# State-space mixer layer with gated norm, quantised context product and expert feed-forward

A Trainium2 kernel in Tile, and a series of changes to it. Each change is traced through the code, then its result is given.

The kernel normalises 512 tokens, then walks through 64 channel tiles in 8 groups as a three-stage pipeline: in each step `z` is projected, `z1` is convolved, gated and given its decay matrices, and `z2` joins `pair`, whose tiles `heads` and `gated` turn into outputs. TensorE does projections, transposes and products into eight PSUM banks, where the tags `misc`, `py`, `po` and `seed` have one bank each and `ps_proj` has four. ScalarE applies activations and copies out of PSUM, VectorE does the scans, convolutions and combinations, and GpSimd does sums in SBUF. Most projections and output products use seven half-size products in place of eight. Semaphores are generated from the tracked reads and writes, and a tile waits for a slot of its tag until an earlier tile's accesses are over.

## The inputs

The reference program's inputs, by name, type and shape:

~~~text
x: float32 [2, 256, 512]
ctx_4096: float32 [2, 512, 512]
L0_attn_norm_w: float32 [512]
L0_attn_in_proj_w: float32 [18560, 512]
L0_attn_conv_w: float32 [10240, 4]
L0_attn_conv_b: float32 [10240]
L0_attn_dt_bias: float32 [128]
L0_attn_A_log: float32 [128]
L0_attn_Dp: float32 [128]
L0_attn_gnorm_w: float32 [8192]
L0_attn_out_proj_w: float32 [512, 8192]
L0_xattn_x1_scale: float32 [1]
L0_xattn_x1_zp: float32 [1]
L0_xattn_x2_scale: float32 [1]
L0_xattn_x2_zp: float32 [1]
L0_ffn_W: float32 [512, 512]
L0_ffn_b: float32 [512]
L0_ffn_A: float32 [512, 32]
L0_ffn_Bmat: float32 [32, 512]
L0_ffn_LiMEs: float32 [8, 32]
~~~

## The kernel

This version passes the check below. Parts that the changes do not touch are left out, as marked.

~~~python
from contextlib import ExitStack
import concourse.bass as bass
import concourse.tile as tile
from concourse import bass_isa, mybir
from concourse._compat import with_exitstack
F32 = mybir.dt.float32
AF = mybir.ActivationFunctionType
ALU = mybir.AluOpType
AX = mybir.AxisListType
PSUM = bass.MemoryType.PSUM
P = 128
NB = 2
NT = 4
T = NT * P
S = T // NB
D = 512
KD = D // P
NG = 8
GJ = 8
HD = 64
DI = NG * GJ * P
NE = 8
RANK = 32
NA = T // 2
NR = T + NB * P
WARMUP = 20
ROUND = 12582912.0
GATE0, HID0, B0, C0, DT0 = 0, 64, 128, 136, 144
def power(nc, pool, var, n, name):
    r0 = pool.tile([P, n], F32, tag="rs_r0", name=f"r0_{name}")
    ex = pool.tile([P, n], F32, tag="rs_ex", name=f"ex_{name}")
    nc.gpsimd.memset(ex[:], -0.5)
    nc.gpsimd.tensor_tensor(r0[:], var, ex[:], ALU.pow)
    return r0
def newton(engine, pool, out, r0, var, n, name):
    t0 = pool.tile([P, n], F32, tag="rs_t0", name=f"t0_{name}")
    engine.tensor_tensor(t0[:], r0[:], r0[:], ALU.mult)
    engine.tensor_tensor(t0[:], t0[:], var, ALU.mult)
    engine.tensor_scalar(t0[:], t0[:], -0.5, 1.5, ALU.mult, ALU.add)
    engine.tensor_tensor(out, r0[:], t0[:], ALU.mult)
# ... lines 41 to 66 left out
):
# ... lines 68 to 70 left out
    const = ctx.enter_context(tc.tile_pool(name="const", bufs=1))
    wpool = ctx.enter_context(tc.tile_pool(name="weights", bufs=4))
    small = ctx.enter_context(tc.tile_pool(name="small", bufs=2))
    acc = const.tile([P, NT, D], F32, name="acc")
# ... lines 75 to 77 left out
    ones = const.tile([P, P], F32, name="ones")
    ramp = const.tile([P, P], F32, name="ramp")
    ident = const.tile([P, P], F32, name="ident")
    nw = const.tile([P, KD], F32, name="nw")
    nc.sync.dma_start(out=nw[:], in_=norm_w)
    dtb = const.tile([P, 1], F32, name="dtb")
    alog = const.tile([P, 1], F32, name="alog")
    cw = const.tile([P, 80, 4], F32, name="cw")
    cb = const.tile([P, 80], F32, name="cb")
    ncw = const.tile([P, NG, 4], F32, name="ncw")
    gw = const.tile([P, NG * GJ], F32, name="gw")
    dsk = const.tile([P, NG * GJ], F32, name="dsk")
    sc = const.tile([P, 4], F32, name="sc")
    rsc = const.tile([P, 4], F32, name="rsc")
    hT = const.tile([P, KD, T], F32, name="hT")
    dt = const.tile([P, NT, P], F32, name="dt")
    dram = ctx.enter_context(tc.tile_pool(name="scratch", bufs=1, space=bass.MemoryType.DRAM))
    decays = dram.tile([P, NR], F32, name="decays")
    kvq = dram.tile([NB * 2, P, 2, D], F32, name="kvq")
    main = ctx.enter_context(ExitStack())
    ps_y = main.enter_context(tc.tile_pool(name="ps_y", bufs=1, space=PSUM))
    ps_misc = main.enter_context(tc.tile_pool(name="ps_misc", bufs=1, space=PSUM))
    ps_seed = main.enter_context(tc.tile_pool(name="ps_seed", bufs=1, space=PSUM))
    ps_out = main.enter_context(tc.tile_pool(name="ps_out", bufs=1, space=PSUM))
    pool = main.enter_context(tc.tile_pool(name="main", bufs=2))
    proj = ctx.enter_context(ExitStack())
    ps_proj = proj.enter_context(tc.tile_pool(name="ps_proj", bufs=2, space=PSUM))
    seed = ps_seed.tile([P, T], F32, tag="seed", name="seed")
    nc.vector.memset(ones[:], 1.0)
    nc.vector.tensor_tensor_scan(ramp[:], ones[:], ones[:], 0.0, ALU.mult, ALU.add)
    rowno = ps_misc.tile([P, P], F32, tag="misc", name="rowno")
    nc.tensor.matmul(rowno[:], ramp[0:1, :], ones[0:1, :], start=True, stop=True)
    nc.vector.tensor_tensor(ident[:], rowno[:], ramp[:], ALU.is_equal)
    warmup = ps_out.tile([P, P], F32, tag="po", name="warmup")
    for n in range(WARMUP):
        nc.tensor.matmul(warmup[:], ones[:], ones[:], start=True, stop=True)
    with ExitStack() as first:
        pro = first.enter_context(tc.tile_pool(name="pro", bufs=1))
        wdt = pool.tile([P, KD, P], F32, tag="conv", name="wdt")
# ... lines 117 to 119 left out
        mv = small.tile([P, NT, 2], F32, name="mv", bufs=1)
        for t in range(NT):
            st = pro.tile([P, 6], F32, tag="st", name=f"st_{t}", bufs=2)
            nc.vector.bn_stats(st[:], acc[:, t, :])
            nc.vector.bn_aggr(mv[:, t, :], st[:])
        both = pro.tile([P, NT], F32, name="both")
        nc.vector.tensor_scalar(both[:], mv[:, :, 1], 1.0 + 1e-5, 1e-10, ALU.mult, ALU.add)
        rboth = pro.tile([P, NT], F32, name="rboth")
        r0 = pro.tile([P, NT], F32, name="r0_both")
# ... lines 129 to 131 left out
        xh = [wpool.tile([P, 2, D], F32, tag="w", name=f"xh_{n}") for n in range(2)]
        pts = []
        for b in range(NB):
            for t in range(2):
                tt = 2 * b + t
                nc.vector.tensor_scalar(
                    xh[b][:, t, :], acc[:, tt, :], mv[:, tt, 0:1], rboth[:, tt : tt + 1], ALU.subtract, ALU.mult
                )
            if b == 0:
                halves = [
                    ps.tile([P, 2, S], F32, tag=tag, name=f"pt_0_{tag}")[:]
                    for ps, tag in ((ps_misc, "misc"), (ps_y, "py"))
                ]
            else:
                halves = [
                    ps_proj.tile([P, 2, S], F32, tag=tag, name=f"pt_1_{tag}")[:] for tag in "xy"
                ]
            pts.append(halves)
            for k in range(KD):
                for t in range(2):
                    nc.tensor.transpose(
                        halves[k // 2][:, k % 2, t * P : (t + 1) * P], xh[b][:, t, k * P : (k + 1) * P], ident[:]
                    )
        pdt = ps_out.tile([P, T], F32, tag="po", name="pdt")
        for b in range(NB):
            batch = slice(b * S, (b + 1) * S)
            nc.vector.tensor_tensor(
                hT[:, 0:2, batch], pts[b][0], nw[:, 0:2].unsqueeze(2).to_broadcast([P, 2, S]), ALU.mult
            )
            for k in range(2, KD):
                nc.scalar.mul(hT[:, k, batch], pts[b][1][:, k - 2, :], nw[:, k : k + 1])
            for k in range(KD):
                nc.tensor.matmul(pdt[:, batch], wdt[:, k, :], hT[:, k, batch], start=(k == 0), stop=(k == KD - 1))
        nega = pro.tile([P, 1], F32, name="nega")
        nc.scalar.activation(nega[:], alog[:], AF.Exp)
        nc.vector.tensor_scalar(nega[:], nega[:], -1.0, None, ALU.mult)
        soft0, soft1, soft2 = (
            wpool.tile([P, 4 * T], F32, tag="wo", name=f"soft_{n}", bufs=3) for n in range(3)
# ... lines 170 to 176 left out
        nc.scalar.activation(lg, u, AF.Ln)
        nc.vector.scalar_tensor_tensor(u, u, 1.0, e, ALU.subtract, ALU.subtract)
        nc.vector.tensor_tensor(v, v, u, ALU.subtract)
        nc.vector.tensor_tensor(dth, v, lg, ALU.add)
        nc.scalar.activation(within, dth, AF.Exp, scale=nega[:])
        zeros = pro.tile([P, P], F32, name="zeros")
# ... lines 183 to 195 left out
    def dt_by_tokens():
        ptd = ps_y.tile([P, NT, P], F32, tag="py", name="ptd")
        for t in range(NT):
            nc.tensor.transpose(ptd[:, t, :], dth[:, t * P : (t + 1) * P], ident[:])
        nc.vector.tensor_copy(dt[:], ptd[:])
    res = {}
    def residual(n):
        if n == 0:
            res["var"] = small.tile([P, NT], F32, name="vare", bufs=1)
            nc.vector.tensor_scalar(res["var"][:], mv[:, :, 1], 1e-5, None, ALU.add)
            res["r0"] = power(nc, small, res["var"][:], NT, "l0")
        elif n == 1:
            res["rstd"] = small.tile([P, NT], F32, name="rstd_l0", bufs=1)
            newton(nc.gpsimd, small, res["rstd"][:], res["r0"], res["var"][:], NT, "l0")
        else:
            t = n - 2
            x1 = pool.tile([P, D], F32, tag="conv", name=f"x1_{t}")
            nc.vector.tensor_scalar(
                x1[:], acc[:, t, :], mv[:, t, 0:1], res["rstd"][:, t : t + 1], ALU.subtract, ALU.mult
            )
            nc.gpsimd.tensor_tensor(acc[:, t, :], acc[:, t, :], x1[:], ALU.add)
    def quantise(n):
        b, m = divmod(n, 2)
        w = wpool.tile([P, 2, D], F32, tag="w", name=f"kvin_{n}")
# ... lines 220 to 225 left out
        nc.vector.tensor_scalar(w[:], w[:], 255.0, ROUND, ALU.min, ALU.add)
        nc.vector.tensor_scalar(w[:], w[:], ROUND, sc[:, 3:4], ALU.subtract, ALU.subtract)
        nc.sync.dma_start(out=kvq[n], in_=w[:])
        yield
# ... lines 230 to 233 left out
    hs = const.tile([P, 4, KD // 2, S], F32, name="hs")
    t1, t2, t3, t4 = (hs[:, n] for n in range(4))
    def sum_inputs():
        nc.gpsimd.tensor_tensor(t1, h00, h01, ALU.subtract)
        nc.gpsimd.tensor_tensor(t2, h11, t1, ALU.add)
        nc.gpsimd.tensor_tensor(t3, h11, h01, ALU.subtract)
        nc.gpsimd.tensor_tensor(t4, t2, h10, ALU.subtract)
    def project(pp, w):
        for k in range(KD):
            nc.tensor.matmul(pp, w[:, k, :], hT[:, k, :], start=(k == 0), stop=(k == KD - 1))
    def multiply(out, w, h, clear=False):
        for k in range(KD // 2):
            nc.tensor.matmul(out, w[:, k, :], h[:, k, :], start=clear and k == 0, stop=(k == KD // 2 - 1), skip_group_check=True)
    def by_batch(ap):
        return ap.rearrange("p (b s) -> p b s", b=NB)
    class Conv:
        def __init__(self, dst, pvs, w, c, name):
            self.dst, self.w = dst, w
            self.a = pool.tile([P, T], F32, tag="conv", name=f"conv_{name}")
            av, n = by_batch(self.a[:]), NB // len(pvs)
            self.parts = [(av[:, i * n : (i + 1) * n], pv) for i, pv in enumerate(pvs)]
            for a, pv in self.parts:
                nc.scalar.activation(a, pv, AF.Identity, bias=cb[:, c : c + 1], scale=w[:, 3:4])
        def finish(self):
            for d in range(1, 4):
                for a, pv in self.parts:
                    nc.vector.scalar_tensor_tensor(
                        a[:, :, d:], pv[:, :, : S - d], self.w[:, 3 - d : 4 - d], a[:, :, d:], ALU.mult, ALU.add
                    )
            nc.scalar.activation(self.dst, self.a[:], AF.Silu)
    class Tile:
        def __init__(self, c):
            self.c, self.name, self.plain = c, f"{c}", c <= GJ
            self.rows = HID0 + c, GATE0 + c
            self.lT, self.mT = [], []
    class State:
        def __init__(self, g):
            self.g, self.name, self.plain = g, f"bc_{g}", g <= 1
            self.rows = B0 + g, C0 + g
    def load(z):
        z.w = wpool.tile([P, 2, KD, P], F32, tag="w", name=f"w_{z.name}")
        for n, r in enumerate(z.rows):
            nc.sync.dma_start(out=z.w[:, n], in_=in_w[r])
        if isinstance(z, Tile):
            z.dec = load_decays(z.c)
    def sum_weights(z):
        if not z.plain:
            a11, a12, a21, a22 = (z.w[:, r, h, :] for r in range(2) for h in (lo, hi))
            s = pool.tile([P, 3, KD // 2, P], F32, tag="ws", name=f"ws_{z.name}")
            s1, s2, s4 = (s[:, n] for n in range(3))
            s3 = a21
            nc.gpsimd.tensor_tensor(s1, a21, a22, ALU.add)
            nc.gpsimd.tensor_tensor(s2, s1, a11, ALU.add)
            nc.gpsimd.tensor_tensor(s3, a21, a11, ALU.add)
            nc.gpsimd.tensor_tensor(s4, s2, a12, ALU.add)
            z.a11, z.a12, z.a22, z.s1, z.s2, z.s3, z.s4 = a11, a12, a22, s1, s2, s3, s4
    def begin(z):
        if isinstance(z, State) and z.plain:
            c = ps_out.tile([P, T], F32, tag="po", name=f"c_{z.g}")
            if z.g == 0:
                b = ps_misc.tile([P, T], F32, tag="misc", name="b_0")
            else:
                b = ps_proj.tile([P, T], F32, tag="x", name=f"b_{z.g}")
            z.xy = b[:], c[:]
        else:
            z.xy = [ps_proj.tile([P, T], F32, tag=n, name=f"{n}_{z.name}")[:] for n in "xy"]
        if z.plain:
            for n in range(2):
                project(z.xy[n], z.w[:, n])
            return
        z.h0, z.h1, z.g0, z.all = (z.xy[n][:, half] for n in range(2) for half in (slice(0, S), slice(S, T)))
        multiply(z.g0, z.s3, t3, clear=True)
        multiply(z.all, z.s2, t2)
        multiply(z.h0, z.a11, h00, clear=True)
        multiply(z.h1, z.s1, t1)
    def copy_first(z):
        if not z.plain:
            z.first = pool.tile([P, 2, S], F32, tag="first", name=f"first_{z.name}", bufs=1)
            nc.scalar.copy(z.first[:, 1], z.g0)
            nc.scalar.copy(z.first[:, 0], z.h0)
    def sum_begun(z):
        if not z.plain:
            z.g1 = pool.tile([P, S], F32, tag="g1", name=f"g1_{z.name}")[:]
            u = pool.tile([P, S], F32, tag="u", name=f"u_{z.name}", bufs=1)
            nc.vector.tensor_tensor(u[:], z.all, z.first[:, 0], ALU.subtract)
            nc.vector.tensor_tensor(z.h1, z.h1, u[:], ALU.subtract)
            nc.vector.tensor_tensor(z.g1, z.h1, z.first[:, 1], ALU.add)
            nc.vector.tensor_tensor(z.g0, z.g0, u[:], ALU.subtract)
    def complete(z):
        if not z.plain:
            multiply(z.h0, z.a12, h10)
            multiply(z.h1, z.s4, h11)
            multiply(z.g0, z.a22, t4)
    def start_conv(z):
        if isinstance(z, Tile):
            z.hid = pool.tile([P, T], F32, tag="hid", name=f"hid_{z.c}", bufs=3)
# ... lines 330 to 332 left out
        z.sT = [pool.tile([P, T], F32, tag=f"{n}T", name=f"{n}T_{g}", bufs=1) for n in "bc"]
# ... lines 334 to 336 left out
        else:
            pvs, w = [a.unsqueeze(1) for a in (z.g0, z.g1)], ncw[:, g]
        z.convs.append(Conv(z.sT[1][:], pvs, w, 72 + g, f"c_{g}"))
    def gates(z, half):
        if half == 0:
            z.gate = pool.tile([P, T], F32, tag="gate", name=f"gate_{z.c}", bufs=3)
        cols = slice(half * S, (half + 1) * S)
        if not z.plain:
            nc.scalar.activation(z.gate[:, cols], (z.g0, z.g1)[half], AF.Silu, scale=-1.0)
        elif half == 0:
            nc.scalar.activation(z.gate[:], z.xy[1], AF.Silu)
    def inside(g, bT, cT):
        pcb = ps_misc.tile([P, NT, P], F32, tag="misc", name=f"pcb_{g}")
        for t in range(NT):
            tok = slice(t * P, (t + 1) * P)
            nc.tensor.matmul(pcb[:, t, :], bT[:, tok], cT[:, tok], start=True, stop=True)
        inner = pool.tile([P, NT + NB, P], F32, tag="inner", name=f"inner_{g}")
        nc.scalar.copy(inner[:, 0:NT, :], pcb[:])
        return inner
    def between(g, bT, cT, inner, bank):
        ps, tag = bank
        pcr = ps.tile([P, NB, P], F32, tag=tag, name=f"pcr_{g}")
        for b in range(NB):
            tok0 = slice(b * S, b * S + P)
            tok1 = slice(b * S + P, (b + 1) * S)
            nc.tensor.matmul(pcr[:, b, :], bT[:, tok0], cT[:, tok1], start=True, stop=True)
        nc.scalar.copy(inner[:, NT : NT + NB, :], pcr[:])
    def load_decays(c):
        decs = []
        for n in range(2):
            dec = pool.tile([P, NR], F32, tag="dec", name=f"dec_{c}_{n}", bufs=5)
            loads.append(
                nc.sync.dma_start(out=dec[:], in_=decays[2 * c + n].partition_broadcast(P))
            )
            decs.append(dec)
        return decs
    def by_tokens(z, bank):
        c = z.c
        ps, tag = ((ps_misc, "misc"), (ps_y, "py"))[bank]
        pht = ps.tile([P, NT, 2, HD], F32, tag=tag, name=f"pht_{c}")
        for t in range(NT):
            nc.tensor.transpose(
                pht[:, t].rearrange("p h d -> p (h d)"), z.hid[:, t * P : (t + 1) * P], ident[:]
            )
        z.hc = pool.tile([P, NT, 2, HD], F32, tag="hc", name=f"hc_{c}", bufs=2)
        for t in range(NT):
            for n in range(2):
                h = 2 * c + n
                nc.scalar.mul(z.hc[:, t, n], pht[:, t, n], dt[:, t, h : h + 1])
    def decayed(z, n):
        dec = z.dec[n]
        lT = pool.tile([P, NT + NB, P], F32, tag="lT", name=f"lT_{z.c}_{n}", bufs=3)
        nc.vector.tensor_tensor_scan(
            lT[:, 0:NT, :].rearrange("p t i -> p (t i)"), dec[:, 0:T], seed[:], 0.0, ALU.mult, ALU.add
        )
        nc.vector.tensor_tensor_scan(
            lT[:, 0:NT, :].rearrange("p t i -> p (t i)"), dec[:, 0:T], seed[:], 0.0, ALU.mult, ALU.add
        )
        for b in range(NB):
            nc.scalar.mul(lT[:, NT + b, :], dec[:, T + b * P : T + (b + 1) * P], lT[:, 2 * b, P - 1 : P])
        z.lT.append(lT)
    def weighted(z, n, inner):
        m = pool.tile([P, NT + NB, P], F32, tag="mT", name=f"mT_{z.c}_{n}", bufs=6)
        nc.gpsimd.tensor_tensor(m[:], z.lT[n][:], inner[:], ALU.mult)
        z.mT.append(m)
    def heads(z):
        ps, tag = ((ps_y, "py"), (ps_misc, "misc"))[z.c % 2]
        z.py = ps.tile([P, T], F32, tag=tag, name=f"py_{z.c}")
        for b in range(NB):
            t, x = 2 * b, NT + b
            for s, part in enumerate((slice(t, x + 1, x - t), slice(t + 1, t + 2))):
                for n in range(2):
                    nc.tensor.matmul(
                        z.py[n * HD : (n + 1) * HD, b * S + s * P : (b + 1) * S],
                        z.hc[:, 2 * b + s, n, :],
                        z.mT[n][:, part, :],
                        start=(s == 0),
                        stop=(s == 1),
                    )
    def gated(z, sqsum, yw):
        c, hid, gate, py = z.c, z.hid, z.gate, z.py
        y = pool.tile([P, T], F32, tag="y", name=f"y_{c}", bufs=1)
# ... lines 419 to 424 left out
        else:
            sq = pool.tile([P, T], F32, tag="sq", name=f"sq_{c}", bufs=1)
            nc.scalar.activation(sq[:], y[:], AF.Square)
            nc.gpsimd.tensor_tensor(sqsum[:], sqsum[:], sq[:], ALU.add)
        nc.scalar.mul(yw, y[:], gw[:, c : c + 1])
    def norm(o):
        g = o.g
        pss = ps_y.tile([P, NT, P], F32, tag="py", name=f"pss_{g}")
        for t in range(NT):
            nc.tensor.transpose(pss[:, t, :], o.sqsum[:, t * P : (t + 1) * P], ident[:])
        var = small.tile([P, NT], F32, tag="var", name=f"var_{g}")
        nc.vector.tensor_reduce(var[:], pss[:], AX.X, ALU.add)
        nc.vector.tensor_scalar(var[:], var[:], 1.0 / (GJ * P), 1e-5, ALU.mult, ALU.add)
        o.rstd = small.tile([P, NT], F32, tag="rstd", name=f"rstd_{g}")
        newton(nc.gpsimd, small, o.rstd[:], power(nc, small, var[:], NT, f"g{g}"), var[:], NT, f"g{g}")
    class Out:
        def __init__(self, g):
            self.g, self.plain = g, g == NG - 1
            self.yw, self.wo, self.s1, self.t1, self.banks = [], [], [], [], []
    def new_yw(o):
        o.yw.append(pool.tile([P, 2, T], F32, tag="yw", name=f"yw_{o.g}_{len(o.yw)}", bufs=8))
    def left(o, r, h):
        return [w[:, h, r * S : (r + 1) * S] for w in o.yw]
    def right(o, h, n):
        cols = slice(n * (D // 2), (n + 1) * (D // 2))
        return [w[:, i, h, cols] for w in o.wo for i in range(2)]
    def load_wo(o):
        for m in range(2):
            w = wpool.tile([P, 2, 2, D], F32, tag="wo", name=f"wo_{o.g}_{m}", bufs=3)
            r0 = (o.g * GJ + 4 * m) * P
            nc.sync.dma_start(
                out=w[:], in_=out_w[r0 : r0 + 4 * P].rearrange("(i h p) o -> p i h o", p=P, h=2)
            )
            o.wo.append(w)
    def sum_s1s3(o, k):
        w = o.yw[k]
        s1 = pool.tile([P, S], F32, tag="s1", name=f"s1_{o.g}_{k}", bufs=5)
        nc.gpsimd.tensor_tensor(s1[:], w[:, 0, S:T], w[:, 1, S:T], ALU.add)
        nc.gpsimd.tensor_tensor(w[:, 0, S:T], w[:, 0, 0:S], w[:, 0, S:T], ALU.subtract)
        o.s1.append(s1[:])
    def sum_s2(o, k):
        w = o.yw[k]
        nc.gpsimd.tensor_tensor(w[:, 0, 0:S], o.s1[k], w[:, 0, 0:S], ALU.subtract)
    def sum_s4(o, k):
        w = o.yw[k]
        nc.gpsimd.tensor_tensor(w[:, 1, 0:S], w[:, 1, 0:S], w[:, 0, 0:S], ALU.subtract)
    def sum_t1(o, m):
        w = o.wo[m]
        t1 = pool.tile([P, 2, S], F32, tag="t1", name=f"t1_{o.g}_{m}")
        nc.gpsimd.tensor_tensor(t1[:], w[:, :, 0, S:D], w[:, :, 0, 0:S], ALU.subtract)
        o.t1.append(t1)
    def sum_t2(o, m):
        w = o.wo[m]
        nc.gpsimd.tensor_tensor(w[:, :, 0, 0:S], w[:, :, 1, S:D], o.t1[m][:], ALU.subtract)
    def sum_t3(o, m):
        w = o.wo[m]
        nc.gpsimd.tensor_tensor(w[:, :, 0, S:D], w[:, :, 1, S:D], w[:, :, 0, S:D], ALU.subtract)
    def sum_t4(o, m):
        w = o.wo[m]
        nc.gpsimd.tensor_tensor(w[:, :, 1, 0:S], w[:, :, 0, 0:S], w[:, :, 1, 0:S], ALU.subtract)
    usual_sums = {
        -4: [(sum_s1s3, 0)],
# ... lines 487 to 494 left out
    last_sums = {n + (n >= 4): of for n, of in usual_sums.items()}
    turns_of_sums = [usual_sums] * (NG - 2) + [last_sums]
    def block(o, lhs, rhs, name, split):
        o.po = ps_out.tile([P, 2, S], F32, tag="po", name=f"{name}_{o.g}")
        for t in range(2):
            if t == split:
                yield
            for k in range(GJ // 2):
                nc.tensor.matmul(
                    o.po[:, t, :], lhs[k][:, t * P : (t + 1) * P], rhs[k], start=(k == 0), stop=(k == GJ // 2 - 1)
                )
    def add_block(o, r, n):
        cols = slice(n * (D // 2), (n + 1) * (D // 2))
        for t in range(2):
            tt = 2 * r + t
            nc.vector.scalar_tensor_tensor(
                acc[:, tt, cols], o.po[:, t, :], o.rstd[:, tt : tt + 1], acc[:, tt, cols], ALU.mult, ALU.add
            )
    def seventh(o, m, split):
        sub, add = ALU.subtract, ALU.add
        early = o.g == NG - 2
        split = 1 if split else None
        if m == 0:
            yield from block(o, left(o, 0, 0), right(o, 0, 0), "m1", split)
            o.u = pool.tile([P, 2, S], F32, tag="ou", name=f"ou_{o.g}", bufs=1)
# ... lines 520 to 529 left out
        elif m == 3:
            yield from block(o, o.s1, [t[:, i] for t in o.t1 for i in range(2)], "m5", split)
            o.u4 = pool.tile([P, 2, S], F32, tag="ou4", name=f"ou4_{o.g}", bufs=1)
# ... lines 533 to 549 left out
    def project_out(o, t, tiles):
        for j in tiles:
            nc.tensor.matmul(
                o.banks[t],
                o.yw[j // 2][:, j % 2, t * P : (t + 1) * P],
                o.wo[j // 4][:, j // 2 % 2, j % 2, :],
                start=(j == 0),
                stop=(j == GJ - 1),
            )
    def add_out(o, t):
        nc.vector.scalar_tensor_tensor(
            acc[:, t, :], o.banks[t], o.rstd[:, t : t + 1], acc[:, t, :], ALU.mult, ALU.add
        )
    last = main.enter_context(tc.tile_pool(name="last", bufs=1))
    fa = last.tile([P, KD, RANK], F32, name="fa")
    lim = last.tile([NE, RANK], F32, name="lim")
    limT = last.tile([RANK, NE], F32, name="limT")
    fb8 = last.tile([P, NE], F32, name="fb8")
    s12 = last.tile([P, 1], F32, name="s12")
    mzp = last.tile([P, 1], F32, name="mzp")
    mhalf = last.tile([P, 1], F32, name="mhalf")
    warm = last.tile([P, 1], F32, name="warm")
# ... lines 572 to 585 left out
    def scales():
        nc.vector.tensor_scalar(ncw[:], cw[:, 72:80], -1.0, None, ALU.mult)
        nc.vector.reciprocal(rsc[:, 0:1], sc[:, 0:1])
        nc.vector.reciprocal(rsc[:, 2:3], sc[:, 2:3])
        nc.vector.tensor_tensor(s12[:], sc[:, 0:1], sc[:, 2:3], ALU.mult)
        nc.gpsimd.memset(mhalf[:], -0.5)
    def load_last():
        fbm = pool.tile([P, D], F32, tag="cT", name="fbm", bufs=1)
        ends["fbm"] = fbm
        nc.sync.dma_start(out=fbm[0:RANK, :], in_=ffn_bm)
        nc.sync.dma_start(out=fbm[RANK : RANK + 1, :], in_=ffn_b.rearrange("(o d) -> o d", o=1))
        for n in range(2 * NB):
            w = wpool.tile([P, 2, D], F32, tag="w", name=f"kv_{n}")
            nc.sync.dma_start(out=w[:], in_=kvq[n])
            kv.append(w)
        ends["wf"] = wpool.tile([P, KD, D], F32, tag="wo", name="wf", bufs=3)
        nc.sync.dma_start(out=ends["wf"][:], in_=ffn_w.rearrange("(k p) o -> p k o", p=P))
    class Rows:
        def __init__(self, t):
            self.t, self.acc = t, acc[:, t, :]
        def stats(self, name):
            t = self.t
            st = small.tile([P, 6], F32, tag="t_st", name=f"st_{name}_{t}")
            nc.vector.bn_stats(st[:], self.acc)
            self.mv = small.tile([P, 2], F32, tag="t_mv", name=f"mv_{name}_{t}", bufs=4)
            nc.vector.bn_aggr(self.mv[:], st[:])
            self.var = small.tile([P, 1], F32, tag="t_var", name=f"var_{name}_{t}", bufs=4)
            nc.vector.tensor_scalar(self.var[:], self.mv[:, 1:2], 1e-5, None, ALU.add)
            self.r0 = small.tile([P, 1], F32, tag="t_r0", name=f"r0_{name}_{t}", bufs=4)
            nc.gpsimd.tensor_tensor(self.r0[:], self.var[:], mhalf[:], ALU.pow)
        def scaled(self, name, scale):
            t = self.t
            t0 = small.tile([P, 1], F32, tag="t_t0", name=f"t0_{name}_{t}")
            nc.vector.scalar_tensor_tensor(t0[:], self.r0[:], self.r0[:], self.var[:], ALU.mult, ALU.mult)
            nc.vector.tensor_scalar(t0[:], t0[:], -0.5, 1.5, ALU.mult, ALU.add)
            r = small.tile([P, 1], F32, tag="t_r", name=f"r_{name}_{t}")
            if scale is None:
                nc.vector.tensor_tensor(r[:], self.r0[:], t0[:], ALU.mult)
            else:
                nc.vector.scalar_tensor_tensor(r[:], self.r0[:], t0[:], scale, ALU.mult, ALU.mult)
            self.x = pool.tile([P, D], F32, tag="hid", name=f"x_{name}_{t}", bufs=3)
            nc.vector.tensor_scalar(self.x[:], self.acc, self.mv[:, 0:1], r[:], ALU.subtract, ALU.mult)
        def quantise(self):
            x = self.x
            nc.scalar.activation(x[:], x[:], AF.Relu, bias=sc[:, 1:2])
            nc.vector.tensor_scalar(x[:], x[:], 255.0, ROUND, ALU.min, ALU.add)
            nc.vector.tensor_scalar(x[:], x[:], ROUND, sc[:, 1:2], ALU.subtract, ALU.subtract)
        def transpose(self, name, tag, bufs):
            ps, bank = ((ps_misc, "misc"), (ps_y, "py"))[self.t % 2]
            self.pt = ps.tile([P, KD, P], F32, tag=bank, name=f"pt_{name}_{self.t}")
            for k in range(KD):
                nc.tensor.transpose(self.pt[:, k, :], self.x[:, k * P : (k + 1) * P], ident[:])
            self.xT = pool.tile([P, KD, P], F32, tag=tag, name=f"xT_{name}_{self.t}", bufs=bufs)
            nc.scalar.copy(self.xT[:], self.pt[:])
        def product(self, bank, of, stop=True, ks=range(KD)):
            for k in ks:
                nc.tensor.matmul(bank, self.xT[:, k, :], of(k), start=(k == 0), stop=(stop and k == KD - 1))
    rows = [Rows(t) for t in range(NT)]
    def bank(name):
        return ends["ps"].tile([P, T], F32, tag="bank", name=name)[:]
    def context(t):
        rows[t].pq = bank(f"pq_{t}")
        rows[t].product(rows[t].pq, lambda k: kv[2 * (t // 2) + k // 2][:, k % 2, :])
    def add_context(t):
        nc.vector.scalar_tensor_tensor(acc[:, t, :], rows[t].pq, s12[:], acc[:, t, :], ALU.mult, ALU.add)
    sel = last.tile([P, 2, NB, NE], F32, name="sel")
    def odd(ap):
        return ap.rearrange("p (a two) -> p a two", two=2)[:, :, 1]
    def begin_select():
        ends["pa"] = ps_seed.tile([P, 2, NB, NE], F32, tag="seed", name="pa")
        ends["zT"] = pool.tile([P, T], F32, tag="sqsum", name="zT", bufs=1)
        ends["zp"] = pool.tile([P, T], F32, tag="bT", name="zp", bufs=1)
        nc.gpsimd.memset(ends["zp"][RANK : RANK + 1, :], 1.0)
    def select(t):
        xT, pa, zT, wf = rows[t].xT, ends["pa"], ends["zT"], ends["wf"]
        pz = ps_out.tile([RANK, P], F32, tag="po", name=f"pz_{t}")
# ... lines 662 to 671 left out
    def select_delta(t):
        b, half = divmod(t, 2)
        part = slice(half * HD, (half + 1) * HD)
        tok = slice(t * P, (t + 1) * P)
        nc.tensor.matmul(
            ends["pa"][part, 1, b, :], odd(ends["zT"][0:RANK, tok]), limT[:], start=True, stop=True
        )
    def feed_forward(t, ks=range(KD)):
        if ks[0] == 0:
            rows[t].pf = bank(f"pf_{t}")
        rows[t].product(rows[t].pf, lambda k: ends["wf"][:, k, :], stop=False, ks=ks)
    def weights_of_experts():
# ... lines 684 to 688 left out
        mx = last.tile([P, 2], F32, name="mx")
        nc.vector.tensor_reduce(mx[:], sel[:], AX.XY, ALU.max, apply_absolute_value=True)
        mall = last.tile([P, 2], F32, name="mall")
        nc.gpsimd.partition_all_reduce(mall[:], mx[:], P, bass_isa.ReduceOp.max)
        nc.vector.tensor_scalar(mall[:], mall[:], 1e-6, None, ALU.max)
        nc.vector.reciprocal(mall[:], mall[:])
        lo = last.tile([P, NB, NE], F32, name="lo")
        nc.vector.tensor_scalar(lo[:], sel[:, 0], mall[:, 0:1], None, ALU.mult)
        nc.vector.scalar_tensor_tensor(lo[:], sel[:, 1], mall[:, 1:2], lo[:], ALU.mult, ALU.add)
        def each(ap):
            return ap.unsqueeze(2).to_broadcast([P, NB, NE])
        red = last.tile([P, NB], F32, name="red")
        nc.vector.tensor_reduce(red[:], lo[:], AX.X, ALU.max)
        nc.vector.tensor_tensor(lo[:], lo[:], each(red[:]), ALU.subtract)
        nc.scalar.activation(lo[:], lo[:], AF.Exp, scale=0.5)
        nc.vector.tensor_reduce(red[:], lo[:], AX.X, ALU.add)
        nc.vector.reciprocal(red[:], red[:])
        nc.vector.tensor_tensor(lo[:], lo[:], each(red[:]), ALU.mult)
        top = last.tile([P, NB, NE], F32, name="top")
        for b in range(NB):
            nc.vector.max(top[:, b, :], lo[:, b, :])
        mk = last.tile([P, NB, NE], F32, name="mk")
        nc.vector.tensor_tensor(mk[:], lo[:], each(top[:, :, 1]), ALU.subtract)
        nc.scalar.activation(mk[:], mk[:], AF.Exp, scale=-2.0)
        nc.vector.tensor_scalar(mk[:], mk[:], 1.0, None, ALU.add)
# ... lines 714 to 720 left out
    def experts(lo):
        zT, zp, fbm = (ends[n] for n in ("zT", "zp", "fbm"))
        pwT = ps_misc.tile([NE, NA], F32, tag="misc", name="pwT")
        for b in range(NB):
            nc.tensor.matmul(pwT[:, b * P : (b + 1) * P], lo[:, b, :], ident[:], start=True, stop=True)
        feed_forward(3, range(1, 2))
        wT = last.tile([NE, NA], F32, name="wT")
        nc.vector.tensor_copy(wT[:], pwT[:])
        pmx = ps_y.tile([RANK, NA], F32, tag="py", name="pmx")
        nc.tensor.matmul(pmx[:], lim[:], wT[:], start=True, stop=True)
        feed_forward(3, range(2, KD))
        nc.vector.scalar_tensor_tensor(
            zp[0:RANK, :].rearrange("r (a two) -> r a two", two=2),
            zT[0:RANK, :].rearrange("r (a two) -> r a two", two=2),
            0.5,
            pmx[:].unsqueeze(2).to_broadcast([RANK, NA, 2]),
            ALU.mult,
            ALU.mult,
        )
        for t in range(NT):
            pf = rows[t].pf
            nc.tensor.matmul(pf, zp[0 : RANK + 1, t * P : (t + 1) * P], fbm[0 : RANK + 1, :], start=False, stop=True)
        for t in range(NT):
            pf = rows[t].pf
            out_t = pool.tile([P, D], F32, tag="lT", name=f"out_{t}", bufs=3)
            nc.vector.tensor_tensor(out_t[:], acc[:, t, :], pf, ALU.add)
            nc.sync.dma_start(out=out[t * P : (t + 1) * P, :], in_=out_t[:])
    outs = [Out(g) for g in range(NG)]
    ends_of = []
    def finish(pair):
        for z in pair:
            heads(z)
        for z in pair:
            g, j = divmod(z.c, GJ)
            o = outs[g]
            if j == 0:
                o.sqsum = pool.tile([P, T], F32, tag="sqsum", name=f"sqsum_{g}", bufs=1)
            if j % 2 == 0:
                new_yw(o)
            gated(z, o.sqsum, o.yw[-1][:, j % 2, :])
    GT = GJ + 1
    BC = GJ // 2
    order = []
    for g in range(NG):
        for q in range(GT):
            if q != BC:
                order.append((g, q, Tile(g * GJ + q - (q > BC))))
            elif g + 1 < NG:
                order.append((g, q, State(g + 1)))
    order += [(NG, q, None) for q in range(2)]
    usual = {1: (0, 0), 2: (1, 1), 4: (2, 0), 5: (3, 0), 6: (4, 0), 7: (5, 0), 8: (6, 1)}
    turns = [usual] * (NG - 2) + [{1: (0, 0), 2: (1, 0), 3: (3, 0), 5: (2, 0), 6: (4, 0), 7: (5, 0), 8: (6, 0)}]
    going = []
    inner = {}
    last_o = outs[NG - 1]
    def products_of_state(g, q):
        if g < NG and q == GT - 2:
            inner[g] = inside(g, *state.sT)
        if g < NG and q == GT - 1:
            between(g, *state.sT, inner[g], (ps_misc, "misc"))
    pair = []
    sum_inputs()
    load(order[0][2])
# ... lines 784 to 788 left out
    for s, (g, q, z) in enumerate(order):
        z1, z2 = (order[s - n][2] if s >= n else None for n in (1, 2))
        tile1 = isinstance(z1, Tile)
        c = g * GJ + q - (q > BC) if q != BC or g == NG else None
        if z:
            begin(z)
        if order[min(s + 1, len(order) - 1)][2]:
            load(order[s + 1][2])
            sum_weights(order[s + 1][2])
        while ends_of:
            ends_of.pop()()
        n, part = divmod(s - GJ, GT)
        if 0 <= n < 2 * NB and part <= 2:
            if part == 0:
                part_of_context = quantise(n)
            next(part_of_context)
        if z1:
            start_conv(z1)
        if tile1:
            gates(z1, 0)
        if z:
            copy_first(z)
        if g > 0:
            products_of_state(g + 1, q)
        if tile1 and s > 1:
            decayed(z1, 0)
            weighted(z1, 0, inner[z1.c // GJ])
        if s == 1:
            state.convs[1].finish()
        if z1:
            if tile1:
                gates(z1, 1)
            z1.convs[0].finish()
        if q == 2 and 0 < g < NG:
            norm(outs[g - 1])
        if z:
            sum_begun(z)
        if z1 and not tile1:
            z1.convs[1].finish()
            state = z1
        for o, turn in ((outs[g] if g < NG else None, q - GT), (outs[g - 1], q)):
            if o and 0 <= o.g <= g and not o.plain:
                for stage, n in turns_of_sums[o.g].get(turn, ()):
                    stage(o, n)
        if tile1 and s > 1:
            decayed(z1, 1)
            weighted(z1, 1, inner[z1.c // GJ])
        if s == 1:
            inner[0] = inside(0, *state.sT)
            between(0, *state.sT, inner[0], (ps_y, "py"))
            nc.vector.tensor_copy(
                seed[:].rearrange("p (t i) -> p t i", t=NT), ident[:].unsqueeze(1).to_broadcast([P, NT, P])
            )
            for n in range(2):
                decayed(z1, n)
            for n in range(2):
                weighted(z1, n, inner[0])
        if g == 0:
            products_of_state(1, q)
        if g == NG and q == 0 or 0 < g < NG and q == 1:
            with tc.issue_after(loads[7].ins):
                load_wo(outs[g - 1])
        for n in (1, 2):
            turn = q + (n - 1) * GT
            if 0 <= g - n < NG - 1 and turn in turns[g - n]:
                going.append(seventh(outs[g - n], *turns[g - n][turn]))
        if going and next(going[0], True):
            going.pop()
        if g == NG and q == 0:
            proj.close()
            ends["ps"] = main.enter_context(tc.tile_pool(name="ps_tail", bufs=4, space=PSUM))
            last_o.banks.append(ps_out.tile([P, T], F32, tag="po", name="po_0")[:])
            project_out(last_o, 0, range(6))
        elif g == NG:
            last_o.banks += [bank(f"po_{t}") for t in range(1, NT)]
            project_out(last_o, 1, range(6))
            project_out(last_o, 2, range(2))
        if s == 0:
            begin(state)
            start_conv(state)
            state.convs[0].finish()
            dt_by_tokens()
        if isinstance(z2, Tile):
            pair.append(z2)
        done = len(pair) == 2 or len(pair) == 1 and q < 2 and g > 0
        if done:
            finish(pair)
            pair = []
        if z:
            complete(z)
        if tile1:
            by_tokens(z1, int(done))
        if 2 <= s < 2 + 2 + NT:
            residual(s - 2)
        if s == 1:
            scales()
        if isinstance(z, Tile) and z.c == NG * GJ - 1:
            load_last()
    project_out(last_o, 0, range(6, 7))
    project_out(last_o, 2, range(2, 6))
    norm(last_o)
    project_out(last_o, 0, range(7, GJ))
    add_out(last_o, 0)
# ... lines 892 to 905 left out
    for t in range(2):
        rows[t].transpose("l1", "hc", 2)
    for t in range(2, NT):
        rows[t].scaled("l1", rsc[:, 0:1])
# ... lines 910 to 920 left out
    for t in range(2, NT):
        rows[t].transpose("l1", "hc", 2)
    context(2)
    add_context(2)
    rows[2].stats("l2")
    rows[2].scaled("l2", None)
    for t in range(2):
        rows[t].transpose("l2", "dec", 5)
    context(3)
    nc.scalar.activation(warm[:], rows[1].mv[:, 1:2], AF.Exp, scale=-1.0)
# ... lines 931 to 938 left out
    for t in range(2, NT):
        rows[t].transpose("l2", "dec", 5)
    feed_forward(1, range(2))
    for t in range(2, NT):
# ... lines 943 to 950 left out
def kernel(**inputs):
# ... lines 952 to 986 left out
    for name, v in operands:
        v = np.ascontiguousarray(v)
        arrays[f"in_{name}"] = v
        args.append(
            nc.dram_tensor(f"in_{name}", v.shape, mybir.dt.from_np(v.dtype), kind="ExternalInput").ap()
        )
    args.append(nc.dram_tensor("out_0", (T, D), F32, kind="ExternalOutput").ap())
# ... lines 994 to 998 left out
~~~

## The check

Each version is built for the chip and then run in the instruction-level simulator with its race detector on. The run must end, and the outputs must be finite and agree with the reference within bounds. A version can fail by a data race (a PSUM bank conflict among them), a semaphore race, a deadlock, NaN or inf, wrong values, a read of memory that it has not written, or a refusal by the build. The simulator fills memory that was never written with NaN and refuses most reads of bytes that still belong to an earlier tile. Tile gives a tile its slot at its first write; tiles of one tag take their slots in the order in which the code first writes them, while other ready work may be reordered; a deadlock over slots is found when the kernel is built.

## Change 1, to the kernel above

~~~diff
--- before.py
+++ after.py
@@ -314,11 +314,11 @@
     def sum_begun(z):
         if not z.plain:
             z.g1 = pool.tile([P, S], F32, tag="g1", name=f"g1_{z.name}")[:]
-            u = pool.tile([P, S], F32, tag="u", name=f"u_{z.name}", bufs=1)
-            nc.vector.tensor_tensor(u[:], z.all, z.first[:, 0], ALU.subtract)
-            nc.vector.tensor_tensor(z.h1, z.h1, u[:], ALU.subtract)
+            u = z.first[:, 0]
+            nc.vector.tensor_tensor(u, z.all, u, ALU.subtract)
+            nc.vector.tensor_tensor(z.h1, z.h1, u, ALU.subtract)
             nc.vector.tensor_tensor(z.g1, z.h1, z.first[:, 1], ALU.add)
-            nc.vector.tensor_tensor(z.g0, z.g0, u[:], ALU.subtract)
+            nc.vector.tensor_tensor(z.g0, z.g0, u, ALU.subtract)
     def complete(z):
         if not z.plain:
             multiply(z.h0, z.a12, h10)
@@ -378,6 +378,9 @@
             nc.tensor.transpose(
                 pht[:, t].rearrange("p h d -> p (h d)"), z.hid[:, t * P : (t + 1) * P], ident[:]
             )
+        z.pht = pht
+    def times_dt(z):
+        c, pht = z.c, z.pht
         z.hc = pool.tile([P, NT, 2, HD], F32, tag="hc", name=f"hc_{c}", bufs=2)
         for t in range(NT):
             for n in range(2):
@@ -808,6 +811,8 @@
             gates(z1, 0)
         if z:
             copy_first(z)
+        if isinstance(z2, Tile):
+            times_dt(z2)
         if g > 0:
             products_of_state(g + 1, q)
         if tile1 and s > 1:
~~~

The change computes `u` in place in `z.first[:, 0]` instead of a tile of its own, and moves the scaling of `pht` into `hc` out of `by_tokens` into `times_dt`, called one step later. Two things are to be checked: whether no tile of `pht`'s tag is first written between `by_tokens` and `times_dt`, and whether nothing needs the copied `z.h0` once `u` overwrites it.

`by_tokens(z1, ...)` writes `pht` at the end of a step into the single slot of `misc` or `py`. In the next step the same tile is `z2`, and the eight `nc.scalar.mul` of `times_dt` read it right after `copy_first`. The printed lines between the two calls take PSUM only in `begin`, from `ps_proj` or `ps_out`; its `misc` tile `b_0` belongs to `s == 0`, before any `by_tokens`. Every `pcb`, `pcr`, `pss` and `py` of the step stands after `times_dt`, so each finds the readers of `pht` ahead of it. `times_dt` also precedes `finish`, and a pair needs only the two `hc` slots.

`copy_first` puts `z.h0` into `z.first[:, 0]`, and the only printed reader of that copy is the subtraction that now overwrites it. Its output and second input are the same elements, so each value is read before it is replaced. The updates of `z.h1` and `z.g0` want `u`, and `z.g1` reads `z.first[:, 1]`. `complete` accumulates onto `z.h0` in PSUM, not onto the copy.

Verdict: it passes the check.

Result: the version passed the check.

## Change 2, to the kernel above

~~~diff
--- before.py
+++ after.py
@@ -104,10 +104,10 @@
     ps_proj = proj.enter_context(tc.tile_pool(name="ps_proj", bufs=2, space=PSUM))
     seed = ps_seed.tile([P, T], F32, tag="seed", name="seed")
     nc.vector.memset(ones[:], 1.0)
-    nc.vector.tensor_tensor_scan(ramp[:], ones[:], ones[:], 0.0, ALU.mult, ALU.add)
+    nc.vector.tensor_tensor_scan(ident[:], ones[:], ones[:], 0.0, ALU.mult, ALU.add)
     rowno = ps_misc.tile([P, P], F32, tag="misc", name="rowno")
-    nc.tensor.matmul(rowno[:], ramp[0:1, :], ones[0:1, :], start=True, stop=True)
-    nc.vector.tensor_tensor(ident[:], rowno[:], ramp[:], ALU.is_equal)
+    nc.tensor.matmul(rowno[:], ident[0:1, :], ones[0:1, :], start=True, stop=True)
+    nc.vector.tensor_tensor(ident[:], rowno[:], ident[:], ALU.is_equal)
     warmup = ps_out.tile([P, P], F32, tag="po", name="warmup")
     for n in range(WARMUP):
         nc.tensor.matmul(warmup[:], ones[:], ones[:], start=True, stop=True)
@@ -379,10 +379,12 @@
                 pht[:, t].rearrange("p h d -> p (h d)"), z.hid[:, t * P : (t + 1) * P], ident[:]
             )
         z.hc = pool.tile([P, NT, 2, HD], F32, tag="hc", name=f"hc_{c}", bufs=2)
-        for t in range(NT):
-            for n in range(2):
-                h = 2 * c + n
-                nc.scalar.mul(z.hc[:, t, n], pht[:, t, n], dt[:, t, h : h + 1])
+        nc.vector.tensor_tensor(
+            z.hc[:],
+            pht[:],
+            dt[:, :, 2 * c : 2 * c + 2].unsqueeze(3).to_broadcast([P, NT, 2, HD]),
+            ALU.mult,
+        )
     def decayed(z, n):
         dec = z.dec[n]
         lT = pool.tile([P, NT + NB, P], F32, tag="lT", name=f"lT_{z.c}_{n}", bufs=3)
~~~

The change builds the ramp in `ident` and compares it there in place, and replaces the eight scalar multiplies that fill `z.hc` with one vector multiply. Two things are to be checked: whether `ident` keeps its ramp until the `rowno` matmul and the comparison have read it, and whether the broadcast of `dt` gives each token and head of `pht` its own factor.

The scan fills every row of `ident` with 1 to 128. The `rowno` matmul reads row 0 of it and gives `rowno[i, j]` = i + 1. The comparison is the next writer of `ident`, and it reads `rowno`, so it cannot start until the matmul has completed and thereby read its row. Within the comparison, output and second input are the same elements, each read before its own write; i + 1 equals j + 1 only on the diagonal. The warm-up matmuls read `ones`, and the transposes that use `ident` come later in the code. The ramp therefore lasts as long as it is needed.

`pht` and `z.hc` both have the shape `[P, NT, 2, HD]`. The slice `dt[:, :, 2 * c : 2 * c + 2]` is `[P, NT, 2]`, and the broadcast repeats each value over the 64 columns of `HD`. Element (t, n) is thus multiplied by `dt[:, t, 2 * c + n]`, the former `h`. Only `pht` lies in PSUM, which keeps to the one PSUM tensor input that the Trainium skill's PSUM page allows VectorE. `pht` is still consumed inside `by_tokens`.

Verdict: it passes the check.

Result: the version passed the check.

## Change 3, to the kernel above

~~~diff
--- before.py
+++ after.py
@@ -378,6 +378,9 @@
             nc.tensor.transpose(
                 pht[:, t].rearrange("p h d -> p (h d)"), z.hid[:, t * P : (t + 1) * P], ident[:]
             )
+        z.pht = pht
+    def times_dt(z):
+        c, pht = z.c, z.pht
         z.hc = pool.tile([P, NT, 2, HD], F32, tag="hc", name=f"hc_{c}", bufs=2)
         for t in range(NT):
             for n in range(2):
@@ -386,9 +389,6 @@
     def decayed(z, n):
         dec = z.dec[n]
         lT = pool.tile([P, NT + NB, P], F32, tag="lT", name=f"lT_{z.c}_{n}", bufs=3)
-        nc.vector.tensor_tensor_scan(
-            lT[:, 0:NT, :].rearrange("p t i -> p (t i)"), dec[:, 0:T], seed[:], 0.0, ALU.mult, ALU.add
-        )
         nc.vector.tensor_tensor_scan(
             lT[:, 0:NT, :].rearrange("p t i -> p (t i)"), dec[:, 0:T], seed[:], 0.0, ALU.mult, ALU.add
         )
@@ -813,6 +813,8 @@
         if tile1 and s > 1:
             decayed(z1, 0)
             weighted(z1, 0, inner[z1.c // GJ])
+        if isinstance(z2, Tile):
+            times_dt(z2)
         if s == 1:
             state.convs[1].finish()
         if z1:
~~~

The change moves the scaling of `pht` into `times_dt`, called a step later after `decayed` and `weighted`, and drops one of two identical scans. Two things are to be checked: whether `pht` can give up its slot to the `pcb` or `pcr` that `products_of_state` writes earlier in the code, and whether the one remaining scan leaves `lT` complete for its readers.

`times_dt(z2)` holds the only reads of `pht`, eight `nc.scalar.mul`, and is called after `products_of_state(g + 1, q)`. Take g = 1, q = 7. There q equals `GT - 2`, so `inside(2, ...)` writes `pcb` in `misc`, a tag with one slot. `z2` is `Tile(12)`. Its `by_tokens` ran at q = 6, when `z2` was `State(2)` and `pair` was empty, so `done` was False and its `pht` took `misc`.

The `pcb` matmuls now wait for that slot, 1 of 1 held. `nc.scalar.copy(inner[:, 0:NT, :], pcb[:])` waits for the matmuls. In code order, which `tc.manual_schedule` fixes on ScalarE in this kernel, the multiplies stand behind this copy, and only they release `pht`. The circle is closed. Group 0 calls `products_of_state` after `times_dt`, so this is the first meeting; `pcr` and the `pht` of `Tile(13)` would collide likewise one step later.

The dropped scan had the same inputs, initial value and output as the one kept, which fills all 512 elements of `lT[:, 0:NT, :]`. The slot circle alone stops the build.

Verdict: it deadlocks.

Result: the version deadlocked.

~~~text
DeadlockException: Deadlock detected!
Tile wo_1_1_1919 (needed by I-1920, InstDMACopy from kernel.py::455) is waiting for a slot of tag 'wo' of pool 'weights' (bufs=3); all of that tag's slots are held by wo_0_0_1001, wo_0_1_1003, wo_1_0_1917.
Tile dec_15_1_1554 (needed by I-1555, InstDMACopy from kernel.py::369) is waiting for a slot of tag 'dec' of pool 'main' (bufs=5); all of that tag's slots are held by dec_13_0_1358, dec_13_1_1360, dec_14_0_1473, dec_14_1_1475, dec_15_0_1552.
Tile w_17_1761 (needed by I-1762, InstDMACopy from kernel.py::276) is waiting for a slot of tag 'w' of pool 'weights' (bufs=4); all of that tag's slots are held by kvin_1_1656, w_14_1470, w_15_1549, w_16_1644.
[cut]
~~~

## Change 4, on top of change 1

~~~diff
--- before.py
+++ after.py
@@ -378,9 +378,6 @@
             nc.tensor.transpose(
                 pht[:, t].rearrange("p h d -> p (h d)"), z.hid[:, t * P : (t + 1) * P], ident[:]
             )
-        z.pht = pht
-    def times_dt(z):
-        c, pht = z.c, z.pht
         z.hc = pool.tile([P, NT, 2, HD], F32, tag="hc", name=f"hc_{c}", bufs=2)
         for t in range(NT):
             for n in range(2):
@@ -811,8 +808,6 @@
             gates(z1, 0)
         if z:
             copy_first(z)
-        if isinstance(z2, Tile):
-            times_dt(z2)
         if g > 0:
             products_of_state(g + 1, q)
         if tile1 and s > 1:
~~~

The change removes `times_dt` and puts the scaling of `pht` into `hc` back at the end of `by_tokens`, leaving `u` in place in `z.first[:, 0]`. Two things are to be checked: whether two `hc` slots suffice when `by_tokens` writes a tile's `hc` a step before `heads` may read it, and whether `sum_begun` reads only `u` from `z.first[:, 0]` after overwriting it.

`by_tokens(z1, int(done))` stands after `finish` in each step and now writes `hc` there. If the step is not `done`, at most one tile is left in `pair`; with the `hc` of `z1` that makes two, the number of slots. In the next step `z1` has become `z2` and joins, `pair` reaches 2, and `heads` reads both before the next `by_tokens`. When the entry behind is a `State`, it writes no `hc`. At q = 0 and 1 of a later group, singles finish at once. No step needs a third slot. The multiplies read `pht` directly after its transposes, so its bank is given up before any later tile of `misc` or `py`.

In `sum_begun` the first subtraction reads `z.first[:, 0]` and writes `u` over the same elements. The two later subtractions, into `z.h1` and `z.g0`, want exactly `u`. The addition into `z.g1` reads `z.first[:, 1]`, which nothing has overwritten. The next `copy_first` is a step later and waits for the one `first` slot, so `u` outlives its readers.

Verdict: it passes the check.

Result: the version passed the check.

## Change 5, to the kernel above

~~~diff
--- before.py
+++ after.py
@@ -378,6 +378,9 @@
             nc.tensor.transpose(
                 pht[:, t].rearrange("p h d -> p (h d)"), z.hid[:, t * P : (t + 1) * P], ident[:]
             )
+        z.pht = pht
+    def times_dt(z):
+        c, pht = z.c, z.pht
         z.hc = pool.tile([P, NT, 2, HD], F32, tag="hc", name=f"hc_{c}", bufs=2)
         for t in range(NT):
             for n in range(2):
@@ -386,9 +389,6 @@
     def decayed(z, n):
         dec = z.dec[n]
         lT = pool.tile([P, NT + NB, P], F32, tag="lT", name=f"lT_{z.c}_{n}", bufs=3)
-        nc.vector.tensor_tensor_scan(
-            lT[:, 0:NT, :].rearrange("p t i -> p (t i)"), dec[:, 0:T], seed[:], 0.0, ALU.mult, ALU.add
-        )
         nc.vector.tensor_tensor_scan(
             lT[:, 0:NT, :].rearrange("p t i -> p (t i)"), dec[:, 0:T], seed[:], 0.0, ALU.mult, ALU.add
         )
@@ -808,11 +808,15 @@
             gates(z1, 0)
         if z:
             copy_first(z)
+        if isinstance(z2, Tile):
+            times_dt(z2)
         if g > 0:
             products_of_state(g + 1, q)
         if tile1 and s > 1:
             decayed(z1, 0)
             weighted(z1, 0, inner[z1.c // GJ])
+        if isinstance(z2, Tile):
+            times_dt(z2)
         if s == 1:
             state.convs[1].finish()
         if z1:
~~~

The change moves the scaling of `pht` into `times_dt`, calls it twice per tile, before `products_of_state` and after `weighted`, and drops one of two identical scans. Two things are to be checked: whether `pht`, read again by the second call, can yield its slot to `pcb` or `pcr`, and whether two `hc` slots suffice for two allocations per tile until `heads` has read the last.

Each call of `times_dt(z2)` reads `pht` with eight `nc.scalar.mul`, and the second call stands after `products_of_state(g + 1, q)`. At g = 1, q = 7, which equals `GT - 2`, `inside(2, ...)` writes `pcb` in `misc`, one slot. `z2` is `Tile(12)`; its `by_tokens` ran at q = 6 with `pair` empty and `done` False, so its `pht` holds that slot.

The first call's reads do not release `pht`, because eight more follow. The `pcb` matmuls wait for the slot, `nc.scalar.copy(inner[:, 0:NT, :], pcb[:])` waits for the matmuls, and in code order, which `tc.manual_schedule` fixes on ScalarE in this kernel, the second call's multiplies stand behind that copy. Only those multiplies free the slot, so all three wait on each other. In group 0 `products_of_state` follows both calls, so group 1 is where the circle first closes.

The two `hc` slots are enough: the first call's tile loses its name `z.hc` unread and is released after its writes, leaving one live tile for each member of the pair. The remaining scan fills the same 512 elements. The build cannot place `pcb`.

Verdict: it deadlocks.

Result: the version deadlocked.

~~~text
DeadlockException: Deadlock detected!
Tile wo_1_1_2063 (needed by I-2064, InstDMACopy from kernel.py::455) is waiting for a slot of tag 'wo' of pool 'weights' (bufs=3); all of that tag's slots are held by wo_0_0_1073, wo_0_1_1075, wo_1_0_2061.
Tile dec_15_1_1662 (needed by I-1663, InstDMACopy from kernel.py::369) is waiting for a slot of tag 'dec' of pool 'main' (bufs=5); all of that tag's slots are held by dec_13_0_1457, dec_13_1_1459, dec_14_0_1581, dec_14_1_1583, dec_15_0_1660.
Tile w_17_1887 (needed by I-1888, InstDMACopy from kernel.py::276) is waiting for a slot of tag 'w' of pool 'weights' (bufs=4); all of that tag's slots are held by kvin_1_1773, w_14_1578, w_15_1657, w_16_1761.
[cut]
~~~
